# A change to a kernel

A Trainium2 kernel in Tile for eight cores. Each change is traced through the code before it is run; then its result is given, and at the end why.

## The reference

~~~python
import numpy as np
import jax
import jax.numpy as jnp
def _softmax(x, axis=-1):
    return jax.nn.softmax(x, axis=axis)
def _gelu(x):
    return jax.nn.gelu(x, approximate=True)
def _silu(x):
    return jax.nn.silu(x)
def _sigmoid(x):
    return jax.nn.sigmoid(x)
def _layernorm(x, axis=-1, eps=1e-05):
    m = jnp.mean(x, axis=axis, keepdims=True)
    v = jnp.var(x, axis=axis, keepdims=True)
    return (x - m) / jnp.sqrt(v + eps)
def _scatter_add(tgt, idx, src, axis=0):
    return tgt.at[idx].add(src)
def _segment_sum(src, seg, n):
    return jax.ops.segment_sum(src, seg, n)
kernel_name = 'mk_recurrent_d1_jaxref_r8_bebc3c'
def setup_float32(seed: int=0):
    np.random.seed(seed)
    _w = jnp.asarray
    def _L0_attn_setup():
        import jax, jax.numpy as jnp
        import numpy as np
        B, T, D, DF, K = (4, 256, 128, 2, 7)
        H = D * DF
        def _causal_dwconv(v, w, b):
            lhs = v.transpose(0, 2, 1)
            rhs = w[:, None, :]
            y = jax.lax.conv_general_dilated(lhs, rhs, window_strides=(1,), padding=[(w.shape[-1] - 1, 0)], dimension_numbers=('NCH', 'OIH', 'NCH'), feature_group_count=w.shape[0])
            return y.transpose(0, 2, 1) + b
        def _ssm(v, log_decay, mix_w, mix_b):
            decay = jax.nn.sigmoid(log_decay)
            a = jnp.broadcast_to(decay, v.shape)
            def comb(c1, c2):
                a1, b1 = c1
                a2, b2 = c2
                return (a1 * a2, b1 * a2 + b2)
            _, y = jax.lax.associative_scan(comb, (a, v), axis=1)
            return y @ mix_w + mix_b
        key = jax.random.key(0)
        ks = jax.random.split(key, 8)
        sc = 0.02
        return {'x': jax.random.normal(ks[0], (B, T, D), jnp.float32), 'norm_gamma': jnp.ones((D,), jnp.float32), 'norm_beta': jnp.zeros((D,), jnp.float32), 'in_w': jax.random.normal(ks[1], (D, 2 * H), jnp.float32) * sc, 'in_b': jnp.zeros((2 * H,), jnp.float32), 'dw_w': jax.random.normal(ks[2], (H, K), jnp.float32) * sc, 'dw_b': jnp.zeros((H,), jnp.float32), 'log_decay': jax.random.normal(ks[3], (H,), jnp.float32), 'mix_w': jax.random.normal(ks[4], (H, H), jnp.float32) * sc, 'mix_b': jnp.zeros((H,), jnp.float32), 'out_w': jax.random.normal(ks[5], (H, D), jnp.float32) * sc, 'out_b': jnp.zeros((D,), jnp.float32)}
    _L0_attn_in = _L0_attn_setup()
    def _L0_ffn_setup():
        import jax, jax.numpy as jnp
        import numpy as np
        D_MODEL = 128
        HIDDEN = 512
        NUM_EXPERTS = 8
        TOP_K = 2
        DEPTH = 12
        DEPTH_SCALE = 1.0 / np.sqrt(DEPTH)
        key = jax.random.key(0)
        k_x, k_r, k_g, k_u, k_d = jax.random.split(key, 5)
        s_in = 1.0 / np.sqrt(D_MODEL)
        s_hid = 1.0 / np.sqrt(HIDDEN)
        return {'x': jax.random.normal(k_x, (2, 256, D_MODEL), dtype=jnp.float32), 'Wr': jax.random.normal(k_r, (D_MODEL, NUM_EXPERTS), dtype=jnp.float32) * s_in, 'Wg': jax.random.normal(k_g, (NUM_EXPERTS, D_MODEL, HIDDEN), dtype=jnp.float32) * s_in, 'Wu': jax.random.normal(k_u, (NUM_EXPERTS, D_MODEL, HIDDEN), dtype=jnp.float32) * s_in, 'Wd': jax.random.normal(k_d, (NUM_EXPERTS, HIDDEN, D_MODEL), dtype=jnp.float32) * s_hid}
    _L0_ffn_in = _L0_ffn_setup()
    _d = {'L0_attn_x': _L0_attn_in['x'], 'L0_attn_norm_gamma': _L0_attn_in['norm_gamma'], 'L0_attn_norm_beta': _L0_attn_in['norm_beta'], 'L0_attn_in_w': _L0_attn_in['in_w'], 'L0_attn_in_b': _L0_attn_in['in_b'], 'L0_attn_dw_w': _L0_attn_in['dw_w'], 'L0_attn_dw_b': _L0_attn_in['dw_b'], 'L0_attn_log_decay': _L0_attn_in['log_decay'], 'L0_attn_mix_w': _L0_attn_in['mix_w'], 'L0_attn_mix_b': _L0_attn_in['mix_b'], 'L0_attn_out_w': _L0_attn_in['out_w'], 'L0_attn_out_b': _L0_attn_in['out_b'], 'L0_ffn_Wr': _L0_ffn_in['Wr'], 'L0_ffn_Wg': _L0_ffn_in['Wg'], 'L0_ffn_Wu': _L0_ffn_in['Wu'], 'L0_ffn_Wd': _L0_ffn_in['Wd']}
    _x0 = _d['L0_attn_x']
    _d['L0_attn_x'] = jax.random.normal(jax.random.fold_in(jax.random.key(0), 1), (16, 512, 128), dtype=_x0.dtype)
    del _x0
    return _d
def reference_float32(L0_attn_x, L0_attn_norm_gamma, L0_attn_norm_beta, L0_attn_in_w, L0_attn_in_b, L0_attn_dw_w, L0_attn_dw_b, L0_attn_log_decay, L0_attn_mix_w, L0_attn_mix_b, L0_attn_out_w, L0_attn_out_b, L0_ffn_Wr, L0_ffn_Wg, L0_ffn_Wu, L0_ffn_Wd):
    def _L0_attn_ref(x, norm_gamma, norm_beta, in_w, in_b, dw_w, dw_b, log_decay, mix_w, mix_b, out_w, out_b):
        import jax, jax.numpy as jnp
        import numpy as np
        B, T, D, DF, K = (4, 256, 128, 2, 7)
        H = D * DF
        def _causal_dwconv(v, w, b):
            lhs = v.transpose(0, 2, 1)
            rhs = w[:, None, :]
            y = jax.lax.conv_general_dilated(lhs, rhs, window_strides=(1,), padding=[(w.shape[-1] - 1, 0)], dimension_numbers=('NCH', 'OIH', 'NCH'), feature_group_count=w.shape[0])
            return y.transpose(0, 2, 1) + b
        def _ssm(v, log_decay, mix_w, mix_b):
            decay = jax.nn.sigmoid(log_decay)
            a = jnp.broadcast_to(decay, v.shape)
            def comb(c1, c2):
                a1, b1 = c1
                a2, b2 = c2
                return (a1 * a2, b1 * a2 + b2)
            _, y = jax.lax.associative_scan(comb, (a, v), axis=1)
            return y @ mix_w + mix_b
        res = x
        mu = x.mean(-1, keepdims=True)
        var = x.var(-1, keepdims=True)
        xn = (x - mu) * jax.lax.rsqrt(var + 1e-05) * norm_gamma + norm_beta
        u = xn @ in_w + in_b
        g, v = jnp.split(u, 2, axis=-1)
        g = jax.nn.sigmoid(g)
        v = _causal_dwconv(v, dw_w, dw_b) + _ssm(v, log_decay, mix_w, mix_b)
        y = g * v @ out_w + out_b
        return res + y
    def _L0_ffn_ref(x, Wr, Wg, Wu, Wd):
        import jax, jax.numpy as jnp
        import numpy as np
        D_MODEL = 128
        HIDDEN = 512
        NUM_EXPERTS = 8
        TOP_K = 2
        DEPTH = 12
        DEPTH_SCALE = 1.0 / np.sqrt(DEPTH)
        B, T, C = x.shape
        flat_x = x.reshape(-1, C)
        logits = flat_x @ Wr
        top_vals, top_idx = jax.lax.top_k(logits, TOP_K)
        rw = jax.nn.softmax(top_vals.astype(jnp.float32), axis=-1).astype(x.dtype)
        combine = jnp.sum(rw[..., None] * jax.nn.one_hot(top_idx, NUM_EXPERTS, dtype=x.dtype), axis=1)
        g = jnp.einsum('nc,ech->neh', flat_x, Wg)
        u = jnp.einsum('nc,ech->neh', flat_x, Wu)
        h = jax.nn.silu(g) * u
        eo = jnp.einsum('neh,ehc->nec', h, Wd) * DEPTH_SCALE
        out = jnp.einsum('ne,nec->nc', combine, eo)
        return out.reshape(B, T, C)
    x = L0_attn_x
    xn = _layernorm(x, axis=-1)
    s = _L0_attn_ref(xn, L0_attn_norm_gamma, L0_attn_norm_beta, L0_attn_in_w, L0_attn_in_b, L0_attn_dw_w, L0_attn_dw_b, L0_attn_log_decay, L0_attn_mix_w, L0_attn_mix_b, L0_attn_out_w, L0_attn_out_b)
    g = _silu(_L0_ffn_ref(xn, L0_ffn_Wr, L0_ffn_Wg, L0_ffn_Wu, L0_ffn_Wd))
    x = x + s * g
    return x
_drawn_inputs = setup_float32
def setup_float32(seed=0):
    import zlib
    import numpy as np
    out = dict(_drawn_inputs(seed))
    spreads = {'L0_attn_norm_gamma': (1.0, 0.6),
     'L0_attn_norm_beta': (0.0, 0.8),
     'L0_attn_in_b': (0.0, 0.8),
     'L0_attn_dw_b': (0.0, 2.0),
     'L0_attn_mix_b': (0.0, 2.0),
     'L0_attn_out_b': (0.0, 2.0)}
    factors = {'L0_attn_in_w': 8.0,
     'L0_attn_dw_w': 171.409,
     'L0_attn_log_decay': 8.0,
     'L0_attn_mix_w': 8.0,
     'L0_attn_out_w': 8.0}
    for name, (base, spread) in spreads.items():
        noise = np.random.default_rng([zlib.crc32(name.encode()), seed]).standard_normal(out[name].shape)
        drawn = base * np.exp(spread * noise) if base else spread * noise
        out[name] = jnp.asarray(drawn.astype(out[name].dtype))
    for name, factor in factors.items():
        out[name] = (out[name] * factor).astype(out[name].dtype)
    return out
def setup_inputs():
    return {k: jnp.asarray(v).astype(jnp.bfloat16) for k, v in setup_float32(0).items()}
def reference(**inputs):
    out = reference_float32(**{k: v.astype(jnp.float32) for k, v in inputs.items()})
    return jax.tree.map(lambda v: v.astype(jnp.bfloat16), out)
~~~

## The kernel

This version passes the check below.

~~~python
import concourse.bass as bass
import concourse.tile as tile
from concourse import mybir
from concourse.libnrt import get_dma_mask_from_physical, logical_to_physical_core_id, PhysicalAddress
from concourse.masks import make_identity, make_upper_triangular
F32 = mybir.dt.float32
BF = mybir.dt.bfloat16
I32 = mybir.dt.int32
ACT = mybir.ActivationFunctionType
OP = mybir.AluOpType
AX = mybir.AxisListType
ET = mybir.EngineType
NE, HID, T, KC = 8, 512, 512, 7
CAP = 104
EPS = 1e-5
DSCALE = float(1.0 / (12.0 ** 0.5))
def input_shard_spec():
    return {"L0_attn_x": (("core_a", "core_b", "hbm"), None, None)}
def kernel(tc, ins, outs):
    groups = [list(range(8))]
    with (
        tc.sbuf_pool(name="const", bufs=1) as cp,
        tc.sbuf_pool(name="work", bufs=3) as kp,
        tc.psum_pool(name="ps", bufs=1) as pp,
    ):
        recv = cp.tile([128, 16, 512], BF, name="recv")
        with tc.collective(replica_groups=groups, sems=4, shared_outs=[recv[:]]) as cc:
            Kern(tc, ins, outs[0], cc, recv, cp, kp, pp).run()
class Kern:
    def __init__(self, tc, ins, out, cc, recv, cp, kp, pp):
        self.tc, self.nc, self.ins, self.out = tc, tc.nc, ins, out
        self.cc, self.recv, self.cp, self.kp, self.pp = cc, recv, cp, kp, pp
    def t(self, shape, dt, name):
        return self.cp.tile(shape, dt, name=name)
    def bank(self, i):
        return self.PS[:, i, :]
    def bankb(self, i):
        return self.PS[:, i, :].bitcast(BF)[:, 0:512].rearrange("p (n c) -> p n c", n=4)
    def load(self):
        nc, ins, t = self.nc, self.ins, self.t
        S, D = nc.scalar, nc.sync
        self.X = t([128, 8, 128], BF, "X")
        for s in range(2):
            (D if s == 0 else S).dma_start(out=self.X[:, 4 * s : 4 * s + 4, :], in_=ins["L0_attn_x"][s].rearrange("(p n) c -> p n c", n=4))
        def vec(nm, k, eng):
            v = t([128, k], BF, "v_" + nm)
            eng.dma_start(out=v[:], in_=ins["L0_attn_" + nm][:].rearrange("(k p) -> p k", p=128))
            return v
        self.inw = t([128, 512], BF, "inw")
        D.dma_start(out=self.inw[:], in_=ins["L0_attn_in_w"][:, :])
        self.dww = t([128, 2, KC], BF, "dww")
        S.dma_start(out=self.dww[:], in_=ins["L0_attn_dw_w"][:, :].rearrange("(m p) k -> p m k", p=128))
        self.wr = t([128, NE], BF, "wr")
        S.dma_start(out=self.wr[:], in_=ins["L0_ffn_Wr"][:, :])
        self.gam = vec("norm_gamma", 1, D)
        self.bet = vec("norm_beta", 1, D)
        self.inb = vec("in_b", 4, D)
        self.ldc = vec("log_decay", 2, D)
        self.mxw = t([128, 2, 256], BF, "mxw")
        D.dma_start(out=self.mxw[:], in_=ins["L0_attn_mix_w"][:, :].rearrange("(m p) k -> p m k", p=128))
        self.dwb = vec("dw_b", 2, D)
        self.mxb = vec("mix_b", 2, D)
        self.ouw = t([128, 2, 128], BF, "ouw")
        D.dma_start(out=self.ouw[:], in_=ins["L0_attn_out_w"][:, :].rearrange("(m p) k -> p m k", p=128))
        self.oub = t([128, 128], BF, "oub")
        D.dma_start(out=self.oub[:], in_=ins["L0_attn_out_b"][:].partition_broadcast(128))
        self.wg, self.wu, self.wd = [], [], []
        for e in range(NE):
            a, b, d = t([128, HID], BF, f"wg{e}"), t([128, HID], BF, f"wu{e}"), t([128, 4, 128], BF, f"wd{e}")
            D.dma_start(out=a[:], in_=ins["L0_ffn_Wg"][e])
            D.dma_start(out=b[:], in_=ins["L0_ffn_Wu"][e])
            D.dma_start(out=d[:], in_=ins["L0_ffn_Wd"][e].rearrange("(p k) c -> p k c", k=4))
            self.wg.append(a)
            self.wu.append(b)
            self.wd.append(d)
    def consts(self):
        nc, t = self.nc, self.t
        G, V, S = nc.gpsimd, nc.vector, nc.scalar
        self.PS = self.pp.tile([128, 8, 512], F32, name="PS")
        self.zer = t([128, 512], BF, "zer")
        V.memset(self.zer[:], 0.0)
        wm = t([128, 1], F32, "wm")
        V.memset(wm[:], 0.0)
        S.activation(wm[:], wm[:], ACT.Silu)
        self.ones = t([128, 128], BF, "ones")
        V.memset(self.ones[:], 1.0)
        self.ident = t([128, 128], BF, "ident")
        make_identity(nc, self.ident[:])
        self.tie = t([128, NE], F32, "tie")
        G.iota(self.tie[:], [[-1, NE]], base=NE, channel_multiplier=0, allow_small_or_imprecise_dtypes=True)
        self.ltri = t([128, 128], BF, "ltri")
        make_upper_triangular(nc, self.ltri[:], 1.0, diag=False)
        self.iota = t([128, CAP, NE], BF, "iota")
        G.iota(self.iota[:], [[1, CAP], [0, NE]], base=1, channel_multiplier=0, allow_small_or_imprecise_dtypes=True)
        self.accD = t([128, 8, 128], BF, "accD")
        self.st = t([128, 8, 6], F32, "st")
        self.mv = t([128, 8, 2], F32, "mv")
        self.rr = t([128, 2, 8], F32, "rr")
        self.nmr = t([128, 8], F32, "nmr")
        self.xn1 = t([128, 8, 128], BF, "xn1")
        self.xn2 = t([128, 8, 128], BF, "xn2")
        self.xT = t([128, 8, 128], BF, "xT")
        self.sr = t([128, 8, 128], BF, "sr")
        self.xo = t([128, 8, 128], BF, "xo")
        self.G = t([128, 8, CAP, NE], BF, "G")
        self.Gw = t([128, 8, NE, CAP], BF, "Gw")
        self.GT = t([CAP, NE, 8, 128], BF, "GT")
        self.vb = [t([128, 2, T + 8], BF, f"vb{s}") for s in range(2)]
        for s in range(2):
            V.memset(self.vb[s][:, :, 0:8], 0.0)
        self.diag = t([128, 2, KC, 128], BF, "diag")
        self.dwf = t([128, 2, KC], F32, "dwf")
        self.dec = t([128, 2], F32, "dec")
        self.thd = t([128, 2], F32, "thd")
        self.cbias = t([128, 2], F32, "cbias")
        self.inws = t([128, 512], BF, "inws")
        self.ub = t([128, 4], F32, "ub")
        self.ubh = t([128, 2], F32, "ubh")
        self.cs = t([128, NE], F32, "cs")
        self.ouwh = t([128, 2, 128], BF, "ouwh")
    def mix(self, a, b):
        for i in range(max(len(a), len(b))):
            if i < len(a):
                a[i]()
            if i < len(b):
                b[i]()
    def stats(self, s):
        V = self.nc.vector
        r = range(4 * s, 4 * s + 4)
        return [lambda n=n: V.bn_stats(self.st[:, n, :], self.X[:, n, :]) for n in r] + [
            lambda n=n: V.bn_aggr(self.mv[:, n, :], self.st[:, n, :]) for n in r]
    def rstd(self, s):
        V, t = self.nc.vector, self.t
        a = slice(4 * s, 4 * s + 4)
        var = self.mv[:, a, 1]
        ve, y, w = (t([128, 2, 4], F32, f"{k}{s}") for k in ("ve", "ynr", "wnr"))
        L = [
            lambda: V.tensor_scalar(ve[:, 0, :], var, EPS, None, OP.add),
            lambda: V.tensor_scalar(ve[:, 1, :], var, 1.0 + EPS, EPS * EPS, OP.mult, OP.add),
            lambda: V.tensor_scalar(y[:].bitcast(I32), ve[:].bitcast(I32), -0.5, 1596981241.0, OP.mult, OP.add),
        ]
        for it, (ca, cb) in enumerate(((-0.703952253, 1.681914091), (-0.5, 1.5))):
            o = self.rr[:, :, a] if it == 1 else y[:]
            L += [
                lambda ca=ca: V.scalar_tensor_tensor(w[:], y[:], ca, y[:], OP.mult, OP.mult),
                lambda: V.tensor_tensor(w[:], w[:], ve[:], OP.mult),
                lambda cb=cb, o=o: V.scalar_tensor_tensor(o, w[:], cb, y[:], OP.add, OP.mult),
            ]
        return L
    def norm2(self, s):
        V = self.nc.vector
        return [lambda n=n: V.tensor_scalar(self.xn2[:, n, :], self.X[:, n, :], self.mv[:, n, 0:1], self.rr[:, 1, n : n + 1], OP.subtract, OP.mult)
                for n in range(4 * s, 4 * s + 4)]
    def nmr_(self, s):
        a = slice(4 * s, 4 * s + 4)
        self.nc.vector.scalar_tensor_tensor(self.nmr[:, a], self.mv[:, a, 0], -1.0, self.rr[:, 0, a], OP.mult, OP.mult)
    def norm1(self, n):
        self.nc.scalar.activation(self.xn1[:, n, :], self.X[:, n, :], ACT.Identity, bias=self.nmr[:, n : n + 1], scale=self.rr[:, 0, n : n + 1])
    def resid(self, s):
        a = slice(4 * s, 4 * s + 4)
        self.nc.gpsimd.tensor_tensor(self.xo[:, a, :], self.xn1[:, a, :], self.oub[:].unsqueeze(1).to_broadcast([128, 4, 128]), OP.add)
    def raw_t(self, s):
        S, P = self.nc.scalar, self.nc.tensor
        px = self.bankb(s)
        for n in range(4):
            P.transpose(px[:, n, :], self.X[:, 4 * s + n, :], self.ident[:])
        S.copy(self.xT[:, 4 * s : 4 * s + 4, :], px)
    def prep(self):
        V, S, P = self.nc.vector, self.nc.scalar, self.nc.tensor
        ps = self.bank(7)
        for j in range(4):
            P.matmul(ps[:, j : j + 1], self.inw[:, j * 128 : (j + 1) * 128], self.bet[:, 0:1], start=True, stop=True)
        P.matmul(ps[:, 8 : 8 + NE], self.ones[:], self.wr[:], start=True, stop=True)
        S.activation(self.thd[:], self.ldc[:], ACT.Tanh, scale=0.5)
        L = [
            lambda: V.tensor_tensor(self.ub[:], ps[:, 0:4], self.inb[:], OP.add),
            lambda: V.tensor_copy(self.cs[:], ps[:, 8 : 8 + NE]),
            lambda: V.tensor_scalar(self.ubh[:], self.ub[:, 0:2], 0.5, None, OP.mult),
            lambda: V.tensor_scalar(self.dec[:], self.thd[:], 0.5, 0.5, OP.mult, OP.add),
        ]
        return L
    def diags(self, m, eng):
        if eng is self.nc.scalar:
            return [lambda k=k: eng.activation(self.diag[:, m, k, :], self.ident[:], ACT.Identity, scale=self.dwf[:, m, k : k + 1]) for k in range(KC)]
        return [lambda k=k: eng.tensor_scalar(self.diag[:, m, k, :], self.ident[:], self.dwf[:, m, k : k + 1], None, OP.mult) for k in range(KC)]
    def logits(self, s):
        P = self.nc.tensor
        self.plg = self.bank(7)[:, 64:128]
        for n in range(4 * s, 4 * s + 4):
            P.matmul(self.plg[:, n * NE : n * NE + NE], self.xT[:, n, :], self.wr[:], start=True, stop=True)
    def route_tiles(self):
        t = self.t
        sh = self.sh = [128, 8, NE]
        for k in ("lg", "lg2", "eq", "o1", "o2"):
            setattr(self, k, t(sh, F32, k))
        self.A = t(sh, BF, "A")
        self.m1, self.m2, self.q = t([128, 8], F32, "m1"), t([128, 8], F32, "m2"), t([128, 8], F32, "q")
    def route(self, s):
        V = self.nc.vector
        a = slice(4 * s, 4 * s + 4)
        sh = [128, 4, NE]
        tb = self.tie[:].unsqueeze(1).to_broadcast(sh)
        lg, lg2, eq, q = self.lg[:, a, :], self.lg2[:, a, :], self.eq[:, a, :], self.q[:, a]
        plg = self.plg[:, 32 * s : 32 * s + 32].rearrange("p (n e) -> p n e", e=NE)
        def first_max(src, m, oh):
            return [
                lambda: V.tensor_reduce(m, src, AX.X, OP.max),
                lambda: V.tensor_tensor(eq, src, m.unsqueeze(2).to_broadcast(sh), OP.is_equal),
                lambda: V.tensor_tensor(eq, eq, tb, OP.mult),
                lambda: V.tensor_reduce(q, eq, AX.X, OP.max),
                lambda: V.tensor_tensor(oh, tb, q.unsqueeze(2).to_broadcast(sh), OP.is_equal),
            ]
        o1, o2 = self.o1[:, a, :], self.o2[:, a, :]
        return ([
            lambda: V.tensor_tensor(lg, self.mv[:, a, 0].unsqueeze(2).to_broadcast(sh), self.cs[:].unsqueeze(1).to_broadcast(sh), OP.mult),
            lambda: V.tensor_tensor(lg, plg, lg, OP.subtract),
        ] + first_max(lg, self.m1[:, a], o1)
            + [lambda: V.scalar_tensor_tensor(lg2, o1, -3.0e38, lg, OP.mult, OP.add)]
            + first_max(lg2, self.m2[:, a], o2)
            + [lambda: V.tensor_tensor(self.A[:, a, :], o1, o2, OP.add)])
    def place_tiles(self):
        self.pm = self.t(self.sh, BF, "pm")
        self.cw = self.t(self.sh, BF, "cw")
        self.cmx = self.t([128, 2], F32, "cmx")
        self.flag = self.t([1, 1], I32, "flag")
    def place(self, s):
        V, P = self.nc.vector, self.nc.tensor
        a = slice(4 * s, 4 * s + 4)
        A = self.A[:, a, :]
        b = self.bank(5 if s else 7)
        pos, cnt = b[:, 128:160], b[:, 160:176]
        posv = pos.rearrange("p (n e) -> p n e", e=NE)
        P.matmul(pos, self.ltri[:], A.rearrange("p n e -> p (n e)"), start=True, stop=False)
        P.matmul(posv[:, 1::2, :], self.ones[:], A[:, 0::2, :], start=False, stop=True)
        cntv = cnt.rearrange("p (n e) -> p n e", e=NE)
        P.matmul(cntv, self.ones[:], A[:, 0::2, :], start=True, stop=False)
        P.matmul(cntv, self.ones[:], A[:, 1::2, :], start=False, stop=True)
        V.scalar_tensor_tensor(self.pm[:, a, :], posv, 1.0, A, OP.add, OP.mult)
        V.tensor_reduce(self.cmx[:, s : s + 1], cnt, AX.X, OP.max)
        if s:
            V.tensor_scalar(self.flag[:], self.cmx[0:1, 0:1], self.cmx[0:1, 1:2], float(CAP), OP.max, OP.is_gt)
    def weights(self, s):
        S, G, t = self.nc.scalar, self.nc.gpsimd, self.t
        a = slice(4 * s, 4 * s + 4)
        sh = [128, 4, NE]
        df, th, w1, w2 = (t([128, 4], F32, f"{k}{s}") for k in ("df", "thw", "w1_", "w2_"))
        o1, o2 = self.o1[:, a, :], self.o2[:, a, :]
        G.tensor_tensor(df[:], self.m1[:, a], self.m2[:, a], OP.subtract)
        G.tensor_tensor(df[:], df[:], self.rr[:, 0, a], OP.mult)
        S.activation(th[:], df[:], ACT.Tanh, scale=0.5)
        G.tensor_scalar(w1[:], th[:], 0.5, 0.5, OP.mult, OP.add)
        G.tensor_scalar(w2[:], th[:], -0.5, 0.5, OP.mult, OP.add)
        G.tensor_tensor(o1, o1, w1[:].unsqueeze(2).to_broadcast(sh), OP.mult)
        G.tensor_tensor(o2, o2, w2[:].unsqueeze(2).to_broadcast(sh), OP.mult)
        G.tensor_tensor(self.cw[:, a, :], o1, o2, OP.add)
    def trn(self, s):
        S, P, t = self.nc.scalar, self.nc.tensor, self.t
        pt = self.bankb(4)
        for n in range(4):
            P.transpose(pt[:, n, :], self.xn2[:, 4 * s + n, :], self.ident[:])
        xnT = t([128, T], BF, f"xnT{s}")
        S.copy(xnT[:].rearrange("c (p n) -> c p n", n=4), pt.rearrange("c n p -> c p n"))
        return xnT
    def vproj(self, s, xnT):
        S, P = self.nc.scalar, self.nc.tensor
        for m in range(2):
            P.matmul(self.bank(2 + m), self.inws[:, 256 + m * 128 : 384 + m * 128], xnT[:], start=True, stop=True)
        return [lambda m=m: S.activation(self.vb[s][:, m, 8:], self.bank(2 + m), ACT.Identity, bias=self.ub[:, 2 + m : 3 + m]) for m in range(2)]
    def gproj(self, m, xnT, tg, i):
        S, P = self.nc.scalar, self.nc.tensor
        P.matmul(self.bank(i), self.inws[:, m * 128 : 128 + m * 128], xnT[:], start=True, stop=True)
        return lambda: S.activation(tg[:, m, :], self.bank(i), ACT.Tanh, bias=self.ubh[:, m : m + 1], scale=0.5)
    def scan(self, s):
        V, t = self.nc.vector, self.t
        sc = t([128, 2, T], BF, f"sc{s}")
        return sc, [lambda m=m: V.tensor_tensor_scan(sc[:, m, :], self.dec[:, m : m + 1].to_broadcast([128, T]), self.vb[s][:, m, 8:], 0.0, OP.mult, OP.add)
                    for m in range(2)]
    def conv(self, s, m, i):
        P = self.nc.tensor
        for k in range(KC):
            P.matmul(self.bank(i), self.diag[:, m, k, :], self.vb[s][:, m, 2 + k : 2 + k + T], start=(k == 0), stop=False)
    def mixin(self, m, i, sc):
        P = self.nc.tensor
        for q in range(2):
            P.matmul(self.bank(i), self.mxw[:, q, m * 128 : m * 128 + 128], sc[:, q, :], start=False, stop=(q == 1))
    def gate(self, m, i, tg, gv):
        self.nc.vector.scalar_tensor_tensor(gv[:, m, :], self.bank(i), self.cbias[:, m : m + 1], tg[:, m, :], OP.add, OP.mult)
    def yproj(self, s, gv, i):
        S, P = self.nc.scalar, self.nc.tensor
        py = self.bank(i)
        a = slice(4 * s, 4 * s + 4)
        P.matmul(py, self.ident[:], self.xo[:, a, :].rearrange("p n c -> p (n c)"), start=True, stop=False)
        for n in range(4):
            for m in range(2):
                P.matmul(py[:, n * 128 : n * 128 + 128], gv[:, m, n:T:4], self.ouwh[:, m, :], start=False, stop=(n == 3 and m == 1))
        return lambda: S.copy(self.sr[:, a, :], py.rearrange("p (n c) -> p n c", n=4))
    def onehot(self, n):
        V = self.nc.vector
        V.tensor_tensor(self.G[:, n], self.iota[:], self.pm[:, n, :].unsqueeze(1).to_broadcast([128, CAP, NE]), OP.is_equal)
    def wonehot(self, n):
        self.nc.gpsimd.tensor_tensor(self.Gw[:, n], self.G[:, n].rearrange("p j e -> p e j"), self.cw[:, n, :].unsqueeze(2).to_broadcast([128, NE, CAP]), OP.mult)
    def overflow(self):
        tc, nc, t, ins = self.tc, self.nc, self.t, self.ins
        V, S, P, D, G = nc.vector, nc.scalar, nc.tensor, nc.sync, nc.gpsimd
        fv = nc.values_load(self.flag[0:1, 0:1], min_val=0, max_val=1,
                            skip_runtime_bounds_check_because="a comparison writes 0 or 1")
        cwo = t([128, 8, NE], F32, "cwo")
        cwe = t([128, 8], F32, "cwe")
        x1T = t([128, 2, 4, 128], BF, "x1T")
        acc = t([128, 8, 128], F32, "accf")
        hh = t([128, 4, T], BF, "hh")
        sl = t([128, T], BF, "slo")
        a, b, d = t([128, HID], BF, "wgo"), t([128, HID], BF, "wuo"), t([128, 4, 128], BF, "wdo")
        with tc.If(fv > 0, preferred_fallthrough_block=False):
            V.scalar_tensor_tensor(cwo[:], self.pm[:], float(CAP), self.cw[:], OP.is_gt, OP.mult)
            V.memset(acc[:], 0.0)
            for s in range(2):
                p1 = self.bankb(5)
                for n in range(4):
                    P.transpose(p1[:, n, :], self.xn1[:, 4 * s + n, :], self.ident[:])
                V.tensor_copy(x1T[:, s], p1)
            with tc.For_i(0, NE) as e:
                D.dma_start(out=a[:], in_=ins["L0_ffn_Wg"][bass.ds(e, 1)].rearrange("o c h -> c (o h)"))
                D.dma_start(out=b[:], in_=ins["L0_ffn_Wu"][bass.ds(e, 1)].rearrange("o c h -> c (o h)"))
                D.dma_start(out=d[:], in_=ins["L0_ffn_Wd"][bass.ds(e, 1)].rearrange("o (p k) c -> p (o k) c", k=4))
                V.tensor_copy(cwe[:], cwo[:, :, bass.ds(e, 1)].rearrange("p n o -> p (n o)"))
                for s in range(2):
                    xr = x1T[:, s].rearrange("c n p -> c (n p)")
                    for k in range(4):
                        pg, pu = self.bank(2 * (k % 2)), self.bank(2 * (k % 2) + 1)
                        P.matmul(pg[:], a[:, k:HID:4], xr, start=True, stop=True)
                        P.matmul(pu[:], b[:, k:HID:4], xr, start=True, stop=True)
                        S.activation(sl[:], pg[:], ACT.Silu)
                        V.tensor_tensor(hh[:, k, :], pu[:], sl[:], OP.mult)
                    pe = self.bank(4)
                    for n in range(4):
                        for k in range(4):
                            P.matmul(pe[:, n * 128 : n * 128 + 128], hh[:, k, n * 128 : n * 128 + 128], d[:, k, :], start=(k == 0), stop=(k == 3))
                    for n in range(4):
                        q = 4 * s + n
                        V.scalar_tensor_tensor(acc[:, q, :], pe[:, n * 128 : n * 128 + 128], cwe[:, q : q + 1], acc[:, q, :], OP.mult, OP.add)
            V.tensor_copy(self.accD[:], acc[:])
    def gather(self, i):
        S, P = self.nc.scalar, self.nc.tensor
        p, e = divmod(i, NE)
        px = self.bank(4)[:, 0:CAP]
        for j in range(2):
            n = 2 * p + j
            P.matmul(px, self.xn1[:, n, :], self.G[:, n, :, e], start=(j == 0), stop=(j == 1))
        self.xg[i] = self.kp.tile([128, CAP], BF, name="xg")
        S.copy(self.xg[i][:], px)
    def up(self, i):
        V, S, P = self.nc.vector, self.nc.scalar, self.nc.tensor
        e = i % NE
        b = 2 * (i % 2)
        xg = self.xg.pop(i)
        pg, pu = self.bank(b)[:, 0 : 4 * CAP], self.bank(b + 1)[:, 0 : 4 * CAP]
        for ps, w in ((pg, self.wg[e]), (pu, self.wu[e])):
            for k in range(4):
                P.matmul(ps[:, k * CAP : k * CAP + CAP], w[:, k:HID:4], xg[:], start=True, stop=True)
        sl = self.kp.tile([128, 4 * CAP], BF, name="sl")
        S.activation(sl[:], pg, ACT.Silu)
        h = self.h[i] = self.kp.tile([128, 4 * CAP], BF, name="h")
        V.tensor_tensor(h[:], pu, sl[:], OP.mult)
    def down(self, i):
        S, P = self.nc.scalar, self.nc.tensor
        h = self.h.pop(i)
        pe = self.bank(7)[0:CAP, 0:128]
        for k in range(4):
            P.matmul(pe, h[:, k * CAP : k * CAP + CAP], self.wd[i % NE][:, k, :], start=(k == 0), stop=(k == 3))
        self.eo[i] = self.kp.tile([CAP, 128], BF, name="eo", bufs=6)
        S.copy(self.eo[i][:], pe)
    def gt(self, i):
        S, V, P = self.nc.scalar, self.nc.vector, self.nc.tensor
        p, e = divmod(i, NE)
        n0 = 2 * p
        pt = self.bankb(5)
        for j in range(2):
            for r in range(2):
                P.transpose(pt[0:CAP, 2 * j + r, :], self.Gw[:, n0 + r, e + j, :], self.ident[:])
        (S.copy if p == 0 else V.tensor_copy)(self.GT[:, e : e + 2, n0 : n0 + 2, :], pt[0:CAP].rearrange("p (j i) c -> p j i c", j=2))
    def scatter(self, i):
        P = self.nc.tensor
        p, e = divmod(i, NE)
        n0 = 2 * p
        acc = self.bank(6)[:, 256 * (p % 2) : 256 * (p % 2) + 256]
        if e == 0:
            P.matmul(acc, self.ident[:], self.zer[:, 0:256], start=True, stop=False)
        if e == NE - 1:
            P.matmul(acc, self.ident[:], self.accD[:, n0 : n0 + 2, :].rearrange("p n c -> p (n c)"), start=False, stop=False)
        eo = self.eo.pop(i)
        for r in range(2):
            P.matmul(acc[:, r * 128 : r * 128 + 128], self.GT[:, e, n0 + r, :], eo[:], start=False, stop=(e == NE - 1 and r == 1))
    def fin_a(self, p):
        acc = self.bank(6)[:, 256 * (p % 2) : 256 * (p % 2) + 256]
        self.sg[p] = self.t([128, 2, 128], BF, f"sg{p}")
        self.nc.scalar.activation(self.sg[p][:], acc.rearrange("p (n c) -> p n c", n=2), ACT.Silu, scale=DSCALE)
    def fin_b(self, p):
        V = self.nc.vector
        a = slice(2 * p, 2 * p + 2)
        o = self.o[p] = self.t([128, 2, 128], BF, f"o{p}")
        V.tensor_tensor(o[:], self.sr[:, a, :], self.sg[p][:], OP.mult)
        V.tensor_tensor(o[:], o[:], self.X[:, a, :], OP.add)
    def send(self, o, n0, n1, idx, last):
        tc, nc, cc, recv, out = self.tc, self.nc, self.cc, self.recv, self.out
        s, a, b = n0 // 4, n0 % 4, (n1 - 1) % 4 + 1
        eng = [ET.Pool, ET.SP] + ([ET.Activation] if last else [])
        for arm in tc.SwitchCoreId(eng):
            me = arm.logical % 8
            base = arm.logical - me
            phys0 = logical_to_physical_core_id(base, arm.node_id_4)
            if me:
                p0 = PhysicalAddress.from_phys(phys0 % 128, node_id=arm.node_id_4)
                cc.remote_dma(
                    recv[:, 2 * me + s, a * 128 : b * 128],
                    o[:].rearrange("p n c -> p (n c)"),
                    remote_sem=cc.sems[idx],
                    pid=p0.pnc,
                    routing_id=p0.rid,
                    dma_engine_mask=get_dma_mask_from_physical(int(arm) % 128, phys0 % 128),
                )
            else:
                ov = out[:, :, :].rearrange("q (p n) c -> p q n c", n=4)
                nc.sync.dma_start(out=ov[:, s, a:b, :], in_=o[:])
                if idx == 0:
                    cc.wait_entry_barrier(synchronizes=[recv[:]])
                inc = 0
                for r in range(1, 8):
                    pr = logical_to_physical_core_id(base + r, arm.node_id_4) % 128
                    inc += bin(get_dma_mask_from_physical(pr, phys0 % 128)).count("1")
                cc.wait_inc(cc.sems[idx], inc, acquire=[recv[:]])
                for eng, r0, r1 in ((nc.sync, 1, 5), (nc.scalar if last else nc.sync, 5, 8)):
                    eng.dma_start(
                        out=ov[:, 2 * r0 + s : 2 * r1 + s - 1 : 2, a:b, :],
                        in_=recv[:, 2 * r0 + s : 2 * r1 + s - 1 : 2, a * 128 : b * 128].rearrange("p q (n c) -> p q n c", c=128))
    def run(self):
        with self.tc.manual_schedule(engines={ET.PE, ET.Activation, ET.DVE, ET.Pool}):
            self.go()
    def go(self):
        V, G = self.nc.vector, self.nc.gpsimd
        def each(L):
            for f in L:
                f()
        self.load()
        self.consts()
        self.route_tiles()
        self.place_tiles()
        self.xg, self.h, self.eo, self.sg, self.o = {}, {}, {}, {}, {}
        self.warm(8)
        G.memset(self.accD[:], 0.0)
        G.tensor_copy(self.dwf[:], self.dww[:])
        gamf = self.t([128, 1], F32, "gamf")
        self.nc.scalar.copy(gamf[:], self.gam[:])
        self.nc.scalar.activation(self.inws[:], self.inw[:], ACT.Identity, scale=gamf[:, 0:1])
        each(self.stats(0))
        self.raw_t(0)
        self.raw_t(1)
        pre = self.prep()
        each(self.rstd(0))
        each(self.norm2(0))
        each(pre)
        self.nmr_(0)
        each(self.diags(0, G))
        dg1 = self.diags(1, self.nc.scalar)
        each(dg1[:3])
        self.warm(3)
        x0 = self.trn(0)
        self.logits(0)
        self.logits(1)
        self.warm(2)
        tg0, tg1 = (self.t([128, 2, T], BF, f"tg{s}") for s in range(2))
        gv0, gv1 = (self.t([128, 2, T], BF, f"gv{s}") for s in range(2))
        each(self.vproj(0, x0))
        each([self.gproj(m, x0, tg0, m) for m in range(2)])
        each(dg1[3:])
        self.conv(0, 0, 6)
        self.mix(self.route(0), self.stats(1) + self.rstd(1))
        rt1 = self.route(1)
        each(rt1[:2])
        rt1 = rt1[2:]
        self.weights(0)
        self.norm1(0)
        self.norm1(1)
        self.place(0)
        each(self.norm2(1))
        self.conv(0, 1, 5)
        x1 = self.trn(1)
        vb1 = self.vproj(1, x1)
        for n in range(2):
            self.onehot(n)
            self.wonehot(n)
        G.tensor_tensor(self.cbias[:], self.dwb[:], self.mxb[:], OP.add)
        G.tensor_scalar(self.ouwh[:], self.ouw[:], 0.5, None, OP.mult)
        self.gather(0)
        each(vb1)
        sc0, f_sc0 = self.scan(0)
        sc1, f_sc1 = self.scan(1)
        hooks = {i: [] for i in range(40)}
        def at(i, *f):
            hooks[i] += f
        def late(i, f):
            def g():
                r = f()
                hooks[i + 1].insert(0, r)
            at(i, g)
        def plus1(tg):
            return lambda: V.tensor_scalar(tg[:], tg[:], 1.0, None, OP.add)
        def wo(n):
            return [lambda: self.onehot(n), lambda: self.wonehot(n)]
        def n1(n):
            return lambda: self.norm1(n)
        def conv1(m):
            def g():
                self.conv(1, m, 5)
                self.mixin(m, 5, sc1)
                return lambda: self.gate(m, 5, tg1, gv1)
            return g
        def gp1(m):
            return lambda: self.gproj(m, x1, tg1, 5)
        at(0, f_sc0[0], n1(2))
        at(1, f_sc0[1], n1(3))
        at(2, lambda: self.mixin(0, 6, sc0), lambda: self.mixin(1, 5, sc0), plus1(tg0), lambda: self.resid(0))
        at(3, lambda: self.gate(0, 6, tg0, gv0))
        at(4, lambda: self.gate(1, 5, tg0, gv0))
        at(5, *wo(2))
        late(5, lambda: self.yproj(0, gv0, 6))
        at(6, *wo(3))
        at(7, lambda: self.nmr_(1), *rt1[:3], n1(4))
        at(8, *rt1[3:6], n1(5))
        late(9, gp1(0))
        at(9, *rt1[6:9], n1(6))
        at(10, *rt1[9:12], f_sc1[0], n1(7))
        at(11, *rt1[12:], lambda: self.place(1), lambda: self.weights(1))
        at(12, *wo(4), self.overflow)
        late(13, gp1(1))
        at(13, *wo(5))
        at(14, f_sc1[1])
        late(15, conv1(0))
        at(15, plus1(tg1), lambda: self.resid(1))
        late(17, conv1(1))
        late(19, lambda: self.yproj(1, gv1, 5))
        at(18, *wo(6))
        at(20, *wo(7))
        N = 4 * NE
        lag = lambda i: 6 if i < NE else 2
        done = 0
        for i in range(N + 2):
            if i + 1 < N:
                self.gather(i + 1)
            if i < N:
                self.up(i)
            for f in hooks[i]:
                f()
            if i in (5, 6, 7):
                self.gt(2 * (i - 5))
            if i == NE:
                self.gt(6)
            if NE <= i < N and i % 2 == 0:
                self.gt(i)
            while done < N and done + lag(done) <= i and done in self.eo:
                self.scatter(done)
                if done % NE == NE - 1 and done < N - 1:
                    p = done // NE
                    at(i + 1, lambda p=p: self.fin_a(p))
                    at(i + 9 if p < 2 else i + 2, lambda p=p: self.fin_b(p))
                    at(i + 10 if p < 2 else i + 3, lambda p=p: self.send(self.o[p], 2 * p, 2 * p + 2, p, False))
                done += 1
            if 0 <= i - 1 < N:
                self.down(i - 1)
        while done < N:
            self.scatter(done)
            done += 1
        self.fin_a(3)
        self.fin_b(3)
        self.send(self.o[3], 6, 8, 3, True)
    def warm(self, n):
        for _ in range(n):
            self.nc.tensor.matmul(self.bank(3), self.zer[:, 0:128], self.zer[:], start=True, stop=True)
~~~

## The check

Each version is built for the chip and then run in the instruction-level simulator with its race detector on. The run must end, and the outputs must be finite and agree with the reference within bounds. A version can fail by a data race, a semaphore race, a deadlock, NaN or inf, wrong values, a read of memory that it has not written, or a refusal by the build. The simulator fills memory that was never written with NaN and refuses most reads of bytes that still belong to an earlier tile. Tile gives a tile its slot at its first write; tiles of one tag take their slots in the order in which the code first writes them, while other ready work may be reordered; a deadlock over slots is found when the kernel is built.

## Change 1, to the kernel above

~~~diff
--- before.py
+++ after.py
@@ -227,7 +227,7 @@
         V, P = self.nc.vector, self.nc.tensor
         a = slice(4 * s, 4 * s + 4)
         A = self.A[:, a, :]
-        b = self.bank(5 if s else 7)
+        b = self.bank(7 if s else 4)
         pos, cnt = b[:, 128:160], b[:, 160:176]
         posv = pos.rearrange("p (n e) -> p n e", e=NE)
         P.matmul(pos, self.ltri[:], A.rearrange("p n e -> p (n e)"), start=True, stop=False)
@@ -253,19 +253,17 @@
         G.tensor_tensor(o1, o1, w1[:].unsqueeze(2).to_broadcast(sh), OP.mult)
         G.tensor_tensor(o2, o2, w2[:].unsqueeze(2).to_broadcast(sh), OP.mult)
         G.tensor_tensor(self.cw[:, a, :], o1, o2, OP.add)
-    def trn(self, s):
+    def trn(self, s, i):
         S, P, t = self.nc.scalar, self.nc.tensor, self.t
-        pt = self.bankb(4)
+        pt = self.bankb(i)
         for n in range(4):
             P.transpose(pt[:, n, :], self.xn2[:, 4 * s + n, :], self.ident[:])
         xnT = t([128, T], BF, f"xnT{s}")
-        S.copy(xnT[:].rearrange("c (p n) -> c p n", n=4), pt.rearrange("c n p -> c p n"))
-        return xnT
-    def vproj(self, s, xnT):
+        return xnT, lambda: S.copy(xnT[:].rearrange("c (p n) -> c p n", n=4), pt.rearrange("c n p -> c p n"))
+    def vproj(self, s, m, xnT, i):
         S, P = self.nc.scalar, self.nc.tensor
-        for m in range(2):
-            P.matmul(self.bank(2 + m), self.inws[:, 256 + m * 128 : 384 + m * 128], xnT[:], start=True, stop=True)
-        return [lambda m=m: S.activation(self.vb[s][:, m, 8:], self.bank(2 + m), ACT.Identity, bias=self.ub[:, 2 + m : 3 + m]) for m in range(2)]
+        P.matmul(self.bank(i), self.inws[:, 256 + m * 128 : 384 + m * 128], xnT[:], start=True, stop=True)
+        return lambda: S.activation(self.vb[s][:, m, 8:], self.bank(i), ACT.Identity, bias=self.ub[:, 2 + m : 3 + m])
     def gproj(self, m, xnT, tg, i):
         S, P = self.nc.scalar, self.nc.tensor
         P.matmul(self.bank(i), self.inws[:, m * 128 : 128 + m * 128], xnT[:], start=True, stop=True)
@@ -365,10 +363,10 @@
     def down(self, i):
         S, P = self.nc.scalar, self.nc.tensor
         h = self.h.pop(i)
-        pe = self.bank(7)[0:CAP, 0:128]
+        pe = self.bank(4)[0:CAP, 256:384]
         for k in range(4):
             P.matmul(pe, h[:, k * CAP : k * CAP + CAP], self.wd[i % NE][:, k, :], start=(k == 0), stop=(k == 3))
-        self.eo[i] = self.kp.tile([CAP, 128], BF, name="eo", bufs=6)
+        self.eo[i] = self.kp.tile([CAP, 128], BF, name="eo", bufs=10)
         S.copy(self.eo[i][:], pe)
     def gt(self, i):
         S, V, P = self.nc.scalar, self.nc.vector, self.nc.tensor
@@ -464,38 +462,37 @@
         dg1 = self.diags(1, self.nc.scalar)
         each(dg1[:3])
         self.warm(3)
-        x0 = self.trn(0)
+        x0, f = self.trn(0, 4)
+        f()
         self.logits(0)
         self.logits(1)
         self.warm(2)
         tg0, tg1 = (self.t([128, 2, T], BF, f"tg{s}") for s in range(2))
         gv0, gv1 = (self.t([128, 2, T], BF, f"gv{s}") for s in range(2))
-        each(self.vproj(0, x0))
+        each([self.vproj(0, m, x0, 2 + m) for m in range(2)])
         each([self.gproj(m, x0, tg0, m) for m in range(2)])
         each(dg1[3:])
         self.conv(0, 0, 6)
         self.mix(self.route(0), self.stats(1) + self.rstd(1))
+        self.place(0)
+        self.weights(0)
+        self.norm1(0)
+        self.norm1(1)
+        for n in range(2):
+            self.onehot(n)
+            self.wonehot(n)
         rt1 = self.route(1)
         each(rt1[:2])
         rt1 = rt1[2:]
-        self.weights(0)
-        self.norm1(0)
-        self.norm1(1)
-        self.place(0)
         each(self.norm2(1))
-        self.conv(0, 1, 5)
-        x1 = self.trn(1)
-        vb1 = self.vproj(1, x1)
-        for n in range(2):
-            self.onehot(n)
-            self.wonehot(n)
+        self.conv(0, 1, 7)
         G.tensor_tensor(self.cbias[:], self.dwb[:], self.mxb[:], OP.add)
         G.tensor_scalar(self.ouwh[:], self.ouw[:], 0.5, None, OP.mult)
         self.gather(0)
-        each(vb1)
         sc0, f_sc0 = self.scan(0)
         sc1, f_sc1 = self.scan(1)
         hooks = {i: [] for i in range(40)}
+        x1 = []
         def at(i, *f):
             hooks[i] += f
         def late(i, f):
@@ -503,70 +500,74 @@
                 r = f()
                 hooks[i + 1].insert(0, r)
             at(i, g)
+        def trn1():
+            x, f = self.trn(1, 5)
+            x1.append(x)
+            return f
         def plus1(tg):
             return lambda: V.tensor_scalar(tg[:], tg[:], 1.0, None, OP.add)
         def wo(n):
             return [lambda: self.onehot(n), lambda: self.wonehot(n)]
         def n1(n):
             return lambda: self.norm1(n)
-        def conv1(m):
+        def mix1(m):
             def g():
-                self.conv(1, m, 5)
-                self.mixin(m, 5, sc1)
-                return lambda: self.gate(m, 5, tg1, gv1)
+                self.mixin(m, 7, sc1)
+                return lambda: self.gate(m, 7, tg1, gv1)
             return g
-        def gp1(m):
-            return lambda: self.gproj(m, x1, tg1, 5)
+        late(0, trn1)
         at(0, f_sc0[0], n1(2))
-        at(1, f_sc0[1], n1(3))
-        at(2, lambda: self.mixin(0, 6, sc0), lambda: self.mixin(1, 5, sc0), plus1(tg0), lambda: self.resid(0))
+        late(1, lambda: self.vproj(1, 0, x1[0], 5))
+        at(1, f_sc0[1], n1(3), lambda: self.resid(0))
+        late(2, lambda: self.vproj(1, 1, x1[0], 5))
+        at(2, lambda: self.mixin(0, 6, sc0), lambda: self.mixin(1, 7, sc0), plus1(tg0))
         at(3, lambda: self.gate(0, 6, tg0, gv0))
-        at(4, lambda: self.gate(1, 5, tg0, gv0))
+        late(3, lambda: self.gproj(0, x1[0], tg1, 5))
+        at(4, lambda: self.gate(1, 7, tg0, gv0))
+        late(4, lambda: self.gproj(1, x1[0], tg1, 5))
         at(5, *wo(2))
-        late(5, lambda: self.yproj(0, gv0, 6))
+        late(5, lambda: self.yproj(0, gv0, 7))
         at(6, *wo(3))
-        at(7, lambda: self.nmr_(1), *rt1[:3], n1(4))
-        at(8, *rt1[3:6], n1(5))
-        late(9, gp1(0))
-        at(9, *rt1[6:9], n1(6))
-        at(10, *rt1[9:12], f_sc1[0], n1(7))
-        at(11, *rt1[12:], lambda: self.place(1), lambda: self.weights(1))
-        at(12, *wo(4), self.overflow)
-        late(13, gp1(1))
-        at(13, *wo(5))
-        at(14, f_sc1[1])
-        late(15, conv1(0))
-        at(15, plus1(tg1), lambda: self.resid(1))
-        late(17, conv1(1))
-        late(19, lambda: self.yproj(1, gv1, 5))
+        at(6, lambda: self.nmr_(1), *rt1[:3], n1(4))
+        at(7, *rt1[3:6], n1(5))
+        at(8, *rt1[6:9], n1(6))
+        at(9, *rt1[9:], n1(7))
+        at(10, lambda: self.place(1), lambda: self.weights(1))
+        at(11, lambda: self.conv(1, 0, 7), f_sc1[0])
+        at(12, f_sc1[1], self.overflow)
+        late(13, mix1(0))
+        at(13, *wo(4))
+        at(14, *wo(5), plus1(tg1), lambda: self.resid(1))
+        at(15, lambda: self.conv(1, 1, 7))
+        late(15, mix1(1))
+        late(17, lambda: self.yproj(1, gv1, 7))
         at(18, *wo(6))
         at(20, *wo(7))
         N = 4 * NE
-        lag = lambda i: 6 if i < NE else 2
+        gts = {6: 0, 7: 2, 9: 4, 11: 6}
+        for i in range(NE, N, 2):
+            gts[i] = i
+        lag = lambda i: 7 if i < NE else 2
         done = 0
         for i in range(N + 2):
             if i + 1 < N:
                 self.gather(i + 1)
             if i < N:
                 self.up(i)
-            for f in hooks[i]:
-                f()
-            if i in (5, 6, 7):
-                self.gt(2 * (i - 5))
-            if i == NE:
-                self.gt(6)
-            if NE <= i < N and i % 2 == 0:
-                self.gt(i)
-            while done < N and done + lag(done) <= i and done in self.eo:
+            if 0 <= i - 1 < N:
+                self.down(i - 1)
+            if i in gts:
+                self.gt(gts[i])
+            while done < N and done + lag(done) <= i:
                 self.scatter(done)
                 if done % NE == NE - 1 and done < N - 1:
                     p = done // NE
                     at(i + 1, lambda p=p: self.fin_a(p))
-                    at(i + 9 if p < 2 else i + 2, lambda p=p: self.fin_b(p))
-                    at(i + 10 if p < 2 else i + 3, lambda p=p: self.send(self.o[p], 2 * p, 2 * p + 2, p, False))
+                    at(i + 2 + (p == 1) * 2, lambda p=p: self.fin_b(p))
+                    at(i + 3 + (p == 1) * 2, lambda p=p: self.send(self.o[p], 2 * p, 2 * p + 2, p, False))
                 done += 1
-            if 0 <= i - 1 < N:
-                self.down(i - 1)
+            for f in hooks[i]:
+                f()
         while done < N:
             self.scatter(done)
             done += 1
~~~

### Trace

1. The hunks in order.
   - `place`: bank 5/7 becomes 7 for s=1 and 4 for s=0, columns 128:176.
   - `trn` takes a bank and returns its copy as a closure. `vproj` takes m and a bank and returns one closure.
   - `down`: bank 7 columns 0:128 becomes bank 4 columns 256:384; tag `eo` goes from 6 to 10 buffers.
   - Prologue of `go`: `place(0)`, `weights(0)`, `norm1(0..1)` and the one-hots move ahead of `rt1[:2]`. `conv(0,1)` goes to bank 7. `trn(1)` and `vproj(1)` leave the prologue.
   - Hook table: `trn1`, `vproj(1,*)` and `gproj(*,x1)` in bank 5 at hooks 0 to 5; `mix1` replaces `conv1`; `yproj` in bank 7; route, place, scan, `plus1(tg1)` and `resid` are moved.
   - Main loop: `down`, `gt` and `scatter` now run before the hooks. `gts` table, lag 7, `fin_b`/`send` earlier.

2. `place(0)` in bank 4. The last earlier use is `trn(0, 4)`, whose copy `f()` runs at once. `pos` and `cnt` are read by `V.scalar_tensor_tensor(self.pm[:, a, :], posv, ...)` and `V.tensor_reduce(self.cmx...` before `gather(0)` starts a new group in columns 0:104. Each group has ended before the next `start=True` clears bits in that bank. Closed.

3. Bank 7 in the prologue. Could `conv(0, 1, 7)` overwrite logits that are still needed? `route(0)` reads `plg` in its second operation, and `rt1[:2]` includes `V.tensor_tensor(lg, plg, lg, OP.subtract)` for s=1. Both are traced before `conv(0, 1, 7)`. The rest of `rt1` reads only `lg`, `lg2` and SBUF tiles. The results of `prep` left bank 7 in `each(pre)`. Closed.

4. Bank 7 in the loop. `conv(0,1,7)` is open until hook 2, where `self.mixin(1, 7, sc0)` ends it; `gate(1, 7, tg0, gv0)` reads at hook 4. `yproj(0, gv0, 7)` is written at hook 5 and copied at the front of hook 6. `place(1)` uses it at hook 10, then `conv(1, 0, 7)` at 11, its mixin at 13 and its gate at the front of 14. `conv(1, 1, 7)` and its mixin follow at 15, the gate at 16, `yproj(1)` at 17 and its copy at 18. `down` no longer touches bank 7, so no `start=True` falls inside an open group; the Trainium skill's PSUM page says such a start would clear the other group's bits. Closed.

5. Bank 4 in the loop. At trip i: `gather(i+1)` in 0:104 is copied to `xg`, then `down(i-1)` in 256:384 is copied to `eo`. Each group starts and stops before the other starts, and Tile's bank tracking orders the ACT copy against the next PE write. ACT order (xg copy, Silu, eo copy) matches PE order (gather, up, down), so there is no cycle. The overflow block uses bank 4 whole at hook 12, after the copies of that trip. Closed.

6. Bank 5. Hook 0 transposes; copy at the front of hook 1; `vproj` m=0 at hook 1, activation at the front of 2; m=1 at 2, activation at 3; `gproj(0)` at 3, activation at 4; `gproj(1)` at 4, activation at 5. `gt(0)` first uses bank 5 at trip 6. `x1[0]` is evaluated inside lambdas from hook 1 on, after `x1.append(x)` in hook 0. Closed.

7. `eo` and `scatter`. With lag 7, trip 7 has eo 0..6 live (7 tiles) and pops 0. At trip 14 `down(13)` runs first, so 7..13 are live (7 tiles); then scatters 7 to 12 pop. Ten buffers suffice. `done in self.eo` was dropped: for lag 2, eo[done] is made at trip done+1, at most i-1. At trip 33 `scatter(31)` runs. The added space is 4 × 256 B per partition, which is small.

8. `gt` and one-hot order. Scatters 0, 2, 4, 6 run at trips 7, 9, 11, 13; `gts` gives gt 0, 2, 4, 6 at 6, 7, 9, 11. `gt(8)` at trip 8 needs Gw[2], Gw[3], made at hooks 5 and 6. `gather(8)` at trip 7 needs G[3], made at hook 6. `gather(16)` at trip 15 needs G[4], G[5], made at 13 and 14; pm and cw come at hook 10. `gather(24)` at 23 follows hooks 18 and 20. Closed.

9. Scatter banks and ends. `scatter(7)` at trip 14 reads `accD` after overflow at hook 12. `scatter(8)` starts the other half of bank 6 only after group 0 has its `stop`. `fin_a(0)` at hook 15 precedes `scatter(16)` at 18; `fin_a(1)` at 18 precedes `scatter(24)` at 26. `fin_b(2)` at 27 needs `sr` of s=1, copied at 18. Sends fall at hooks 17, 22, 28 and after the loop, in index order. Closed.

10. The s=1 gate and its operand `tg1`. `gproj` writes tanh of half the pre-activation into `tg1`, at hooks 4 and 5. The sigmoid is 0.5·(1+tanh); the 0.5 is in `ouwh` and the 1 comes from `plus1`. For s=0, `plus1(tg0)` sits in hook 2 and the gates in hooks 3 and 4. Is the same true for s=1?
   - `late(13, mix1(0))` runs g at trip 13: the mixin is issued and `hooks[i + 1].insert(0, r)` puts `gate(0, 7, tg1, gv1)` at the front of `hooks[14]`.
   - `at(14, *wo(5), plus1(tg1), lambda: self.resid(1))` holds the only `plus1(tg1)`, behind onehot and wonehot.
   - Trip 14 therefore traces: gate m=0, onehot(5), wonehot(5), `plus1(tg1)`, resid(1).
   - Before the change, `plus1(tg1)` was at hook 15 and the first gate at the front of hook 16.

11. Could the schedule hide it? Both instructions are on VectorE, inside `manual_schedule` with `ET.DVE`, and Tile keeps the later write to `tg1` behind the earlier read. The gate reads tanh, without the 1, on every schedule. `gate(1, 7, tg1, gv1)` runs at hook 16 and is right. So `gv1[:, 0, :]` holds (conv + mix + cbias)·tanh instead of ·(1+tanh), for all 512 tokens of sequence s=1 on each core.

12. Size of the effect. The missing term is (conv + mix + cbias) over 128 of 256 hidden channels, multiplied by `ouwh` in `yproj(1)` and carried to `sr[:, 4:8]`, then multiplied by the FFN gate in `fin_b` and added to X. The check scales the convolution, mix and output weights up and draws biases with spread 2, so the term is not small. It is finite: `tg1` was written and nothing divides.

13. Remaining moves. `resid(0)` at hook 1 follows `n1(3)` in the same hook; `resid(1)` at 14 follows `n1(7)` at 9. `f_sc1` at hooks 11 and 12 follows the `vb[1]` activations at 2 and 3. `conv(1, 0, 7)` follows them as well. `nmr_(1)` is in hook 6, ahead of `n1(4)`. Overflow at 12 follows `place(1)` and `weights(1)` at 10. These close.

14. Weighing. Bank reuse, slots and dependencies are ordered by the lines above, and no race, deadlock or unwritten read was found. The one fault is certain on every schedule: the m=0 gate of s=1 is traced before `plus1(tg1)`. The forecast is a run that ends with finite but wrong values in the second sequence of each core.

Verdict before the run: it gives wrong values (chance of passing: 3 in 100).

### Result

The version gave wrong values.

~~~text
AssertionError: relative error 4.137512e-01 > 2e-2
assert 0.4137511967866273 < 0.02
~~~

## Trying a fix

Step 10 found this fault. The relative error 4.137512e-01 against 2e-2 fits half the hidden channels of `s=1` lacking their 1. A repair must trace `plus1(tg1)` after both `gproj` activations and before the first gate; hook 13 does, and leaves bank 7 alone.

~~~diff
--- before.py
+++ after.py
@@ -537,6 +537,6 @@
         at(12, f_sc1[1], self.overflow)
         late(13, mix1(0))
-        at(13, *wo(4))
-        at(14, *wo(5), plus1(tg1), lambda: self.resid(1))
+        at(13, *wo(4), plus1(tg1))
+        at(14, *wo(5), lambda: self.resid(1))
         at(15, lambda: self.conv(1, 1, 7))
         late(15, mix1(1))
~~~

The last `tg1` activation is at the front of hook 5, and the first `tg1` gate is at the front of hook 14, so an addition in hook 13 lies between them and serves both gates exactly once. No tile, bank or slot is added, and the addition waits only on earlier activations. The remaining risk is a fault that the wrong values hid, in the bank moves or the earlier sends; the recounted order shows none. Chance of passing: 95 in 100.

The patched version passed the check.

The run confirms that tracing `plus1(tg1)` before both gates gives values within the bound; the patched version was not run on a chip. The patch cures the fault: it moves one addition, puts the `m=0` gate behind it, which the formula requires, and gives up no part of the change. Hooks 6 to 12 would also do, or a plain `at` that puts the m=0 gate behind the addition in hook 14. Neither alternative was run.

## Why change 1 failed

The deciding rule is in the code: `hooks[i + 1].insert(0, r)` puts a late closure first in the next hook, so an addition that its gate needs has to stand in an earlier hook or in front of it. Before the change the addition had the hook ahead of the gate. A chip would be harmed as well, since the traced program itself computes the wrong formula.

The trace in hindsight. Step 10 decided it, and step 11 shows that the dependency on `tg1` fixes the order. Recounts agree: 7 live `eo` tiles at trips 7 and 14, gt 0, 2, 4, 6 at trips 6, 7, 9, 11, sends in hooks 17, 22 and 28. The result confirms the size that step 12 only argued for. The run showed no second fault, and the patched version keeps the bank assignments and slot counts that steps 2 to 9 closed.

To carry over. When work is moved between trips of a hook table, write out each trip's real order with the deferred closures at the front, and check that every in-place update of an operand, such as the +1 on a tanh tile, follows the writes that it updates and precedes the first reader that needs the updated value.
